# A change to a kernel

A Trainium2 kernel in raw Bass. Each change is traced through the code before it is run; then its result is given, and at the end why.

## The inputs

From the reference program:

~~~python
kernel_name = 'mk_macaron_d1_jaxref_r8_b293f8'
~~~

The reference program's inputs, by name, type and shape:

~~~text
L0_attn_x: float32 [2, 2048, 128]
L0_attn_rope_cos: float32 [508, 4]
L0_attn_rope_sin: float32 [508, 4]
L0_attn_wq: float32 [128, 128]
L0_attn_wk: float32 [128, 128]
L0_attn_wv: float32 [128, 128]
L0_attn_wo: float32 [128, 128]
L0_attn_q_norm_w: float32 [8]
L0_attn_k_norm_w: float32 [8]
L0_ffn_gate_w: float32 [8, 128]
L0_ffn_w_gate: float32 [8, 128, 176]
L0_ffn_w_up: float32 [8, 128, 176]
L0_ffn_w_down: float32 [8, 176, 128]
L0_ffn_sw_gate: float32 [128, 176]
L0_ffn_sw_up: float32 [128, 176]
L0_ffn_sw_down: float32 [176, 128]
L0_ffn_shared_gate_w: float32 [1, 128]
~~~

## The kernel

This version passes the check below. Parts that the changes do not touch are left out, as marked.

~~~python
from contextlib import ExitStack
# ... lines 2 to 7 stand in the diff
AX = mybir.AxisListType
P = 128
D = 128
BATCH, SEQ = 2, 2048
T = BATCH * SEQ
NT = T // P
BLK = 512
NB = T // BLK
# ... lines 16 to 21 stand in the diff
HEADS, HD = 16, 8
HD1 = HD + 1
BH = BATCH * HEADS
PATCH = 508
KT = SEQ // P
LN_EPS, RMS_EPS = 1e-5, 1e-6
BUFS = 3
PROBS = 4
PRIME = 1
PAIRS = [(0, 0), (0, 1), (0, 2), (1, 0), (1, 1), (2, 0)]
# ... lines 32 to 37 stand in the diff
def build(nc, x_in, rope_cos, rope_sin, wq, wk, wv, wo, q_norm_w, k_norm_w, gate_w, w_gate, w_up,
          w_down, sw_gate, sw_up, sw_down, shared_gate_w, c_ident, c_expert_rows, c_head_rows,
          c_dim_rows, c_pair_rows, c_head_mean, c_swap, c_rank, out):
    x_dram = x_in.rearrange("b (n p) d -> p (b n) d", p=P)
    out_dram = out.rearrange("b (n p) d -> p (b n) d", p=P)
    q_rows = nc.dram_tensor("q_rows", (BH, KR, SEQ), BF16).ap()
    k_rows = nc.dram_tensor("k_rows", (BH, KR, SEQ), BF16).ap()
    o_rows = nc.dram_tensor("o_rows", (BH, HD, SEQ), F32).ap()
    den_rows = nc.dram_tensor("den_rows", (BH, 1, SEQ), F32).ap()
    nc.disable_value_cache = True
    with ExitStack() as ctx:
        def sb(name, shape, dt=F32):
            return ctx.enter_context(nc.sbuf_tensor(name, shape, dt))
        def sem(name):
# ... lines 52 to 61 stand in the diff
        head_rows = sb("head_rows", [HEADS, P])
# ... lines 63 to 108 stand in the diff
        rows32 = tb("ld_rows32", [3 * (E + 1), CH * P])
        dim_rows = tb("ld_dim_rows", [HD, P])
        pair_rows = tb("ld_pair_rows", [HD // 2, 2, P])
        raw_nw = tb("ld_nw", [HD, 2])
        first_turned = P - (PATCH - (TPB - 1) * P)
        block = tmp.enter_context(nc.Block())
        @block.sync
        def _(sp):
            sp.dma_start(ident[:], g["c_ident"]).then_inc(consts, 16)
            for i, w in enumerate(("wq", "wk", "wv", "wo")):
# ... lines 119 to 126 left out
            sp.wait_ge(filled, 2)
            for i, t in enumerate(("rope_cos", "rope_sin")):
                head = P - first_turned
                sp.dma_start(raw_rope[first_turned:P, i, 0, :], g[t][0:head, :]).then_inc(consts, 16)
# ... lines 131 to 158 stand in the diff
            for i in range(4):
                pe.transpose(ps[:, i, 0:D], raw[:, i, :], ident[:]).then_inc(turned, 1)
            pe.transpose(ps[:, 4, 0:E + 1], raw_gate[:], ident[0:E + 1, 0:E + 1]).then_inc(turned, 1)
            pe.matmul(ps[:, 5, 0:2], dim_rows[:], raw_nw[:], start=True, stop=True).then_inc(turned, 1)
            for i in range(2):
# ... lines 164 to 277 stand in the diff
    exped = sem(tag + "_exped")
    split = sem(tag + "_split")
    turned = sem(tag + "_turned")
    kept = sem(tag + "_kept")
    NE = E + 1
    with ExitStack() as tmp:
        def tb(name, shape, dt=F32):
            return tmp.enter_context(nc.sbuf_tensor(f"{tag}_{name}", shape, dt))
        ex = tb("ex", [P, NT, E])
        ex9 = tb("ex9", [P, NT, 1])
        prob = tb("prob", [P, NT, E])
        key = tb("key", [P, NT, E])
        first = tb("first", [P, NT, E])
        both = tb("both", [P, NT, E])
        rest = tb("rest", [P, NT, E])
# ... lines 293 to 295 left out
        parts = tb("parts", [P, NT, 3, NE], BF16)
        block = tmp.enter_context(nc.Block())
# ... lines 298 to 336 left out
        def _(act):
            act.activation(ex9[:], logits[:, :, E:NE], ACT.Exp, scale=-1.0).then_inc(exped, 1)
            act.wait_ge(shifted, 1)
            act.activation(ex[:], ex[:], ACT.Exp).then_inc(exped, 1)
            for b in range(NB):
                act.wait_ge(turned, b + 1)
                act.activation(combT[:, b * BLK:(b + 1) * BLK],
                               ps[0:3 * NE, b % 2, :].bitcast(BF16)[:, 0:BLK], ACT.Copy).then_inc(kept, 1)
        @block.tensor
        def _(pe):
            pe.wait_ge(split, 1)
            for b in range(NB):
                if b >= 2:
                    pe.wait_ge(kept, b - 1)
                for j in range(TPB):
# ... lines 352 to 444 stand in the diff
                q_head, k_head, vals = head_buffers
                for i in range(BUFS):
                    pool.memset(q_head[i][:], 0.0)
                    pool.memset(k_head[i][:], 1.0)
                    pool.memset(vals[i][:, :, HD:32], 0.0).then_inc(zeroed, 1)
                pool.wait_ge(zeroed, BUFS)
                for i in range(BUFS):
                    pool.memset(vals[i][:, :, HD:HD1], 1.0)
        if out_dram is not None:
            @block.sync
            def _(sp):
                with sp.Fori(0, NB) as blk:
                    sp.wait_ge(added, blk + 1 + PRIME)
                    sp.dma_start(out_dram[:, bass.ds(blk * TPB, TPB), :],
                                 x[:, bass.ds(blk * TPB, TPB), :]).then_inc(stored, 16)
                sp.wait_ge(stored, 16 * NB)
def qkv_phase(nc, sem, ps, xnT, weights, norm_w, head_mean, swap, rope, ident, v, q_rows, k_rows):
    projected = sem("qk_projected")
# ... lines 463 to 465 left out
    rooted = sem("qk_rooted")
    raised = sem("qk_raised")
    normed = sem("qk_normed")
# ... lines 469 to 478 left out
    SLOTS = {j: [n for n, pair in enumerate(PAIRS) if pair[0] == j] for j in range(3)}
    KSLOTS = {j: [n for n, pair in enumerate(PAIRS) if pair[1] == j] for j in range(3)}
    with ExitStack() as tmp:
        def tb(name, shape, dt=F32):
            return tmp.enter_context(nc.sbuf_tensor("qk_" + name, shape, dt))
# ... lines 484 to 486 left out
        rstd = tb("rstd", [P, 2, BLK])
        qn = tb("qn", [P, 2, BLK])
        rot = tb("rot", [P, 2, BLK])
        r1 = tb("r1", [P, 2, BLK])
        parts = tb("parts", [P, 2, 3, BLK], BF16)
        vT = tb("vT", [P, BLK])
        block = tmp.enter_context(nc.Block())
        N_ROPE = 2 * 3
        @block.tensor
        def _(pe):
            prime(pe, meaned, v_turned)
            with pe.Fori(0, BATCH) as b:
                for n in range(BPS):
                    blk = b * BPS + n
# ... lines 501 to 508 stand in the diff
                    pe.wait_ge(v_kept, blk + 1 + PRIME)
                    pe.wait_ge(v_done, blk + PRIME)
                    for j in range(TPB):
                        last = pe.transpose(ps[:, 5, j * P:(j + 1) * P], vT[:, j * P:(j + 1) * P], ident[:])
                    last.then_inc(v_turned, 1)
                    if n == BPS - 1:
                        for i in range(2):
                            pe.wait_ge(normed, blk * 2 + i + 1)
                            pe.matmul(ps[:, 6 + i, :], swap[:], qn[:, i, :], start=True, stop=True).then_inc(swapped, 1)
        @block.scalar
        def _(act):
# ... lines 520 to 575 left out
        def _(sp):
            prime(sp, stored)
            with sp.Fori(0, BATCH) as b:
                for n in range(BPS):
                    blk = b * BPS + n
                    for i, (rows, slots) in enumerate(((q_rows, SLOTS), (k_rows, KSLOTS))):
                        heads = rows[bass.ds(b * HEADS, HEADS), :, n * BLK:(n + 1) * BLK]
                        for j in range(3):
                            if j < 2:
                                sp.wait_ge((part0, part1)[j], blk * 2 + i + 1 + (PRIME if j == 0 else 0))
                            else:
                                sp.wait_ge(split, blk * 4 + 2 * i + 2)
# ... lines 588 to 594 stand in the diff
    TURNS = BH - AHEAD
    assert TURNS % BUFS == 0 and STEPS % BUFS == 1
    qk_loaded = [sem(f"at_qk_loaded{i}") for i in range(BUFS)]
# ... lines 598 to 603 left out
    scored = sem("at_scored")
    exped = sem("at_exped")
    weighed = sem("at_weighed")
    values_placed = sem("at_values_placed")
    sums_kept = sem("at_sums_kept")
# ... lines 609 to 618 stand in the diff
        mparts = tb("mparts", [P, MR, KT], BF16)
        mrows = tb("mrows", [MR * KT, P], BF16)
        sums = tb("sums", [P, BLK])
        block = tmp.enter_context(nc.Block())
        S, M, O, X = 0, 3, 6, 7
        @block.gpsimd
        def _(pool):
            def place(h, i):
                head = v[:].rearrange("p b h t d -> p (b h) t d")[:, h, :, :]
                pool.tensor_copy(vals[i][:, :, 0:HD], head).then_inc(values_placed, 1)
# ... lines 629 to 652 left out
            def turn(h, i):
                place_maxima(h + 1, (i + 1) % BUFS)
                sp.wait_ge(weighed, (h + 1) * KT + PRIME)
                load(h + BUFS, i)
                store_sums(h)
# ... lines 658 to 689 left out
            def turn(h, i, last=False):
                for g in range(1, KT):
                    if not (isinstance(h, int) and h == 0 and g < PROBS):
                        act.wait_ge(weighed, h * KT + max(g - PROBS, -1) + 1 + PRIME)
                    exps(h, i, g)
                    if g == LAG + 2 and not last:
                        keep_maxima(h + 1)
                if not last:
                    act.wait_ge(weighed, (h + 1) * KT - PROBS + 1 + PRIME)
                    exps(h + 1, i + 1, 0)
                keep_sums(h)
# ... lines 701 to 726 left out
            def weigh(h, i, g):
                pe.wait_ge(exped, h * STEPS + (g + 1) * CHUNKS)
                if g == 0:
                    pe.wait_ge(values_placed, h + 1)
                    pe.wait_ge(sums_kept, h + PRIME)
                for c in range(CHUNKS):
                    last = pe.matmul(ps[32 * c:32 * c + 32, O, :], vals[i][:, g, :], prob[:, g % PROBS, c, :],
                                     start=(g == 0), stop=(g == KT - 1), skip_group_check=True)
                last.then_inc(weighed, 1)
# ... lines 736 to 770 left out
        def _(dve):
            def maxima(h, i):
# ... lines 773 to 779 left out
                dve.wait_ge(max_step, at + 1)
                dve.wait_ge(max_turned, h + PRIME)
                dve.tensor_copy(mparts[:, 0, :], neg[:]).then_inc(max_step, 1)
                dve.wait_ge(max_step, at + 2)
                dve.tensor_tensor(res[:], neg[:], mparts[:, 0, :], ALU.subtract).then_inc(max_step, 1)
                dve.wait_ge(max_step, at + 3)
                dve.tensor_copy(mparts[:, 1, :], res[:]).then_inc(max_step, 1)
                dve.wait_ge(max_step, at + 4)
                dve.tensor_tensor(mparts[:, 2, :], res[:], mparts[:, 1, :], ALU.subtract).then_inc(max_step, 1)
            with dve.Fori(0, TURNS // BUFS) as it:
                for i in range(BUFS):
# ... lines 791 to 797 stand in the diff
    divided = sem("op_divided")
    projected = sem("op_projected")
    added = sem("op_added")
    with ExitStack() as tmp:
        def tb(name, shape):
            return tmp.enter_context(nc.sbuf_tensor("op_" + name, shape, F32))
        o = tb("o", [P, 2, BLK])
        den = tb("den", [HEADS, 2, BLK])
        inv = tb("inv", [HEADS, 2, BLK])
        oT = tb("oT", [P, 2, BLK])
        block = tmp.enter_context(nc.Block())
        @block.sync
        def _(sp):
            with sp.Fori(0, BATCH) as b:
                for n in range(BPS):
                    blk, i = b * BPS + n, n % 2
                    if n >= 2:
                        sp.wait_ge(divided, blk - 1 + PRIME)
                    else:
                        sp.wait_ge(divided, b * BPS + PRIME)
                    cols = slice(n * BLK, (n + 1) * BLK)
                    heads = bass.ds(b * HEADS, HEADS)
                    sp.dma_start(o[:, i, :], o_rows[heads, :, cols]).then_inc(loaded[i], 16)
                    sp.dma_start(den[:, i, :], den_rows[heads, :, cols]).then_inc(loaded[i], 16)
        @block.vector
        def _(dve):
            prime(dve, divided)
            with dve.Fori(0, BATCH) as b:
                for n in range(BPS):
                    blk, i = b * BPS + n, n % 2
                    dve.wait_ge(loaded[i], (b * (BPS // 2) + n // 2 + 1) * 32)
                    dve.reciprocal(inv[:, i, :], den[:, i, :]).then_inc(inverted, 1)
                    dve.wait_ge(spread, blk + 1)
                    dve.tensor_tensor(oT[:, i, :], o[:, i, :], ps[:, i, :], ALU.mult).then_inc(divided, 1)
# ... lines 832 to 837 stand in the diff
                for n in range(BPS):
                    blk, i = b * BPS + n, n % 2
                    pe.wait_ge(inverted, blk + 1)
                    pe.matmul(ps[:, i, :], head_rows[:], inv[:, i, :], start=True, stop=True).then_inc(spread, 1)
                    pe.wait_ge(divided, blk + 1 + PRIME)
                    for j in range(TPB):
                        last = pe.matmul(ps[:, 2 + i, j * D:(j + 1) * D], oT[:, i, j * P:(j + 1) * P], woT[:],
                                         start=True, stop=True)
                    last.then_inc(projected, 1)
# ... lines 847 to 868 left out
def kernel(**inputs):
# ... lines 870 to 875 left out
    for name in _INS:
        a = _np.ascontiguousarray(inputs[name])
        arrays[f"in_{name}_dram"] = a
        args.append(nc.dram_tensor(f"in_{name}_dram", a.shape, _mybir.dt.from_np(a.dtype), kind="ExternalInput").ap())
    for name, a in _constants().items():
        arrays[f"const_{name}_dram"] = a
        args.append(nc.dram_tensor(f"const_{name}_dram", a.shape, _mybir.dt.from_np(a.dtype), kind="ExternalInput").ap())
    args.append(nc.dram_tensor("out_0_dram", (BATCH, SEQ, D), F32, kind="ExternalOutput").ap())
# ... lines 884 to 886 left out
~~~

## The check

Each version is built for the chip and then run in the instruction-level simulator with its race detector on. The run must end, and the outputs must be finite and agree with the reference within bounds. A version can fail by a data race, a semaphore race, a deadlock, NaN or inf, wrong values, a read of memory that it has not written, or a refusal by the build. The simulator fills memory that was never written with NaN and refuses most reads of bytes that still belong to an earlier tile.

## Change 1, to the kernel above

~~~diff
--- before.py
+++ after.py
@@ -2,6 +2,7 @@
 import concourse.bass as bass
 from concourse import mybir
 F32 = mybir.dt.float32
+F32R = mybir.dt.float32r
 BF16 = mybir.dt.bfloat16
 ALU = mybir.AluOpType
 ACT = mybir.ActivationFunctionType
@@ -16,6 +17,7 @@
 TPB = BLK // P
 BPS = SEQ // BLK
 E = 8
+NE2 = -(-(E + 1) // 2) * 2
 I = 176
 R = (E + 1) * I
 CH = -(-R // P)
@@ -32,6 +34,8 @@
 KR = len(PAIRS) * HD
 MR = 3
 MROW = 96
+HI, LO = 0, 1
+PASSES = [(HI, HI), (HI, LO), (LO, HI)]
 def prime(eng, *sems):
     for s in sems:
         eng.sem_inc(s, PRIME)
@@ -52,10 +56,11 @@
             return ctx.enter_context(nc.semaphore(name))
         ps = ctx.enter_context(nc.psum_tensor("ps", [P, 8, BLK], F32))
         x = sb("x", [P, NT, D])
-        xnT = sb("xnT", [P, T])
-        wgate = sb("wgate", [P, CH * P])
-        wup = sb("wup", [P, CH * P])
-        wdown = sb("wdown", [P, CH, D])
+        stats = sb("stats", [P, NT, 6])
+        xnT = [sb("xnT" + part, [P, T], F32R) for part in ("_hi", "_lo")]
+        wgate = [sb("wgate" + part, [P, CH * P], F32R) for part in ("_hi", "_lo")]
+        wup = [sb("wup" + part, [P, CH * P], F32R) for part in ("_hi", "_lo")]
+        wdown = [sb("wdown" + part, [P, CH, D], F32R) for part in ("_hi", "_lo")]
         ident = sb("ident", [P, P])
         identb = sb("identb", [P, P], BF16)
         expert_rows = sb("expert_rows", [3 * (E + 1), CH * P], BF16)
@@ -63,46 +68,50 @@
         head_mean = sb("head_mean", [P, P])
         swap = sb("swap", [P, P])
         rank = sb("rank", [P, E])
-        gateT = sb("gateT", [P, E + 1])
-        wqT = sb("wqT", [P, D])
-        wkT = sb("wkT", [P, D])
-        wvT = sb("wvT", [P, D])
+        gateT = [sb("gateT" + part, [P, NE2], F32R) for part in ("_hi", "_lo")]
+        wqT = [sb("wqT" + part, [P, D], F32R) for part in ("_hi", "_lo")]
+        wkT = [sb("wkT" + part, [P, D], F32R) for part in ("_hi", "_lo")]
+        wvT = [sb("wvT" + part, [P, D], F32R) for part in ("_hi", "_lo")]
         woT = sb("woT", [P, D])
         norm_w = sb("norm_w", [P, 2])
         rope = sb("rope", [P, 2, BLK])
         logits = sb("logits", [P, NT, E + 1])
         combT = sb("combT", [3 * (E + 1), T], BF16)
         v = sb("v", [P, BATCH, HEADS, KT, HD])
-        work = sb("work", [P, max(CH, PROBS * BPS) * BLK])
         q_head = [sb(f"q_head{i}", [P, SEQ], BF16) for i in range(BUFS)]
         k_head = [sb(f"k_head{i}", [P, SEQ], BF16) for i in range(BUFS)]
         vals = [sb(f"vals{i}", [P, KT, 32]) for i in range(BUFS)]
         load_phase(nc, sem, sb, locals())
-        norm_phase(nc, sem, "n1", ps, x, xnT, ident, gateT, logits)
+        norm_phase(nc, sem, "n1", ps, x, stats, xnT, ident, gateT, logits)
         routing_phase(nc, sem, "r1", ps, logits, rank, identb, combT)
-        expert_phase(nc, sem, "e1", ps, x, xnT, wgate, wup, wdown, expert_rows, combT, ident, work,
-                     None, (q_head, k_head, vals))
-        norm_phase(nc, sem, "n2", ps, x, xnT, ident, None, None)
+        expert_phase(nc, sem, "e1", ps, x, xnT, wgate, wup, wdown, expert_rows, combT, ident,
+                     stats=stats, head_buffers=(q_head, k_head, vals))
+        norm_phase(nc, sem, "n2", ps, x, stats, xnT, ident)
         qkv_phase(nc, sem, ps, xnT, (wqT, wkT, wvT), norm_w, head_mean, swap, rope, ident, v,
                   q_rows, k_rows)
-        attention_phase(nc, sem, ps, v, identb, work, q_head, k_head, vals, q_rows, k_rows, o_rows,
+        attention_phase(nc, sem, ps, v, identb, q_head, k_head, vals, q_rows, k_rows, o_rows,
                         den_rows)
-        output_phase(nc, sem, ps, x, woT, head_rows, o_rows, den_rows)
-        norm_phase(nc, sem, "n3", ps, x, xnT, ident, gateT, logits)
+        output_phase(nc, sem, ps, x, stats, woT, head_rows, o_rows, den_rows)
+        norm_phase(nc, sem, "n3", ps, x, stats, xnT, ident, gateT, logits)
         routing_phase(nc, sem, "r3", ps, logits, rank, identb, combT)
-        expert_phase(nc, sem, "e3", ps, x, xnT, wgate, wup, wdown, expert_rows, combT, ident, work,
-                     out_dram)
+        expert_phase(nc, sem, "e3", ps, x, xnT, wgate, wup, wdown, expert_rows, combT, ident,
+                     out_dram=out_dram)
 def load_phase(nc, sem, sb, g):
     ps, ident = g["ps"], g["ident"]
     loaded = sem("ld_loaded")
+    x_loaded = [sem(f"ld_x_loaded{i}") for i in range(4)]
+    w_loaded = [sem("ld_" + w) for w in ("wgate", "wup", "wdown")]
+    rounded = sem("ld_rounded")
     consts = sem("ld_consts")
     filled = sem("ld_filled")
     turned = sem("ld_turned")
     copied = sem("ld_copied")
+    lows = sem("ld_lows")
     with ExitStack() as tmp:
         def tb(name, shape, dt=F32):
             return tmp.enter_context(nc.sbuf_tensor(name, shape, dt))
         raw = tb("ld_raw", [P, 4, D])
+        raw_w = [tb("ld_raw_" + w, [P, CH * P]) for w in ("wgate", "wup", "wdown")]
         raw_gate = tb("ld_gate", [E + 1, D])
         raw_rope = tb("ld_rope", [P, 2, TPB, HD // 2])
         ropeT = tb("ld_ropeT", [HD // 2, 2, BLK])
@@ -131,28 +140,35 @@
                 sp.dma_start(raw_rope[:, i, 1:TPB, :],
                              g[t][head:PATCH, :].rearrange("(n p) d -> p n d", p=P)).then_inc(consts, 16)
             sp.wait_ge(consts, 16 * 16)
-            sp.wait_ge(loaded, 16 * 15)
+            sp.wait_ge(loaded, 16 * 4)
         @block.gpsimd
         def _(pool):
             n = NT // 4
             for i in range(4):
-                pool.dma_start(g["x"][:, i * n:(i + 1) * n, :], g["x_dram"][:, i * n:(i + 1) * n, :]).then_inc(loaded, 16)
-            pool.dma_start(g["wgate"][:, 0:E * I].rearrange("h (e i) -> h e i", e=E),
-                           g["w_gate"].rearrange("e h i -> h e i")).then_inc(loaded, 16)
-            pool.dma_start(g["wgate"][:, E * I:R], g["sw_gate"]).then_inc(loaded, 16)
-            pool.dma_start(g["wup"][:, 0:E * I].rearrange("h (e i) -> h e i", e=E),
-                           g["w_up"].rearrange("e h i -> h e i")).then_inc(loaded, 16)
-            pool.dma_start(g["wup"][:, E * I:R], g["sw_up"]).then_inc(loaded, 16)
+                pool.dma_start(g["x"][:, i * n:(i + 1) * n, :],
+                               g["x_dram"][:, i * n:(i + 1) * n, :]).then_inc(x_loaded[i], 16)
+            for i, (routed, shared) in enumerate((("w_gate", "sw_gate"), ("w_up", "sw_up"))):
+                pool.dma_start(raw_w[i][:, 0:E * I].rearrange("h (e i) -> h e i", e=E),
+                               g[routed].rearrange("e h i -> h e i")).then_inc(w_loaded[i], 16)
+                pool.dma_start(raw_w[i][:, E * I:R], g[shared]).then_inc(w_loaded[i], 16)
             full = E * I // P
             assert full * P == E * I and (CH - full - 1) * P < I <= (CH - full) * P
-            pool.dma_start(g["wdown"][:, 0:full, :],
-                           g["w_down"].rearrange("e i h -> (e i) h").rearrange("(c p) h -> p c h", p=P)).then_inc(loaded, 16)
-            pool.dma_start(g["wdown"][:, full, :], g["sw_down"][0:P, :]).then_inc(loaded, 16)
-            pool.dma_start(g["wdown"][0:I - P, full + 1, :], g["sw_down"][P:I, :]).then_inc(loaded, 16)
+            down = raw_w[2][:].rearrange("p (c d) -> p c d", c=CH)
+            pool.dma_start(down[:, 0:full, :],
+                           g["w_down"].rearrange("e i h -> (e i) h").rearrange("(c p) h -> p c h", p=P)).then_inc(w_loaded[2], 16)
+            pool.dma_start(down[:, full, :], g["sw_down"][0:P, :]).then_inc(w_loaded[2], 16)
+            pool.dma_start(down[0:I - P, full + 1, :], g["sw_down"][P:I, :]).then_inc(w_loaded[2], 16)
             pool.dma_start(g["head_rows"][:], g["c_head_rows"]).then_inc(loaded, 16)
             pool.dma_start(g["head_mean"][:], g["c_head_mean"]).then_inc(loaded, 16)
             pool.dma_start(g["swap"][:], g["c_swap"]).then_inc(loaded, 16)
             pool.dma_start(g["rank"][:], g["c_rank"]).then_inc(loaded, 16)
+        @block.scalar
+        def _(act):
+            act.wait_ge(filled, 2)
+            for i, w in enumerate(("wgate", "wup", "wdown")):
+                act.wait_ge(w_loaded[i], 16 * (2 if i < 2 else 3))
+                hi = g[w][HI][:] if i < 2 else g[w][HI][:].rearrange("p c d -> p (c d)")
+                act.activation(hi, raw_w[i][:], ACT.Copy).then_inc(rounded, 1)
         @block.tensor
         def _(pe):
             pe.wait_ge(consts, 16 * 16)
@@ -164,114 +180,144 @@
                 for n in range(TPB):
                     last = pe.transpose(ps[0:HD // 2, 6 + i, n * P:(n + 1) * P], raw_rope[:, i, n, :], ident[:])
                 last.then_inc(turned, 1)
+            pe.wait_ge(lows, 4)
             for i in range(2):
                 pe.wait_ge(copied, 7 + i)
                 pe.matmul(ps[:, i, :], pair_rows[:, i, :], ropeT[:, i, :], start=True, stop=True).then_inc(turned, 1)
         @block.vector
         def _(dve):
-            dve.memset(g["wgate"][:, R:], 0.0)
-            dve.memset(g["wup"][:, R:], 0.0)
+            dve.memset(raw_w[0][:, R:], 0.0)
+            dve.memset(raw_w[1][:, R:], 0.0)
+            dve.memset(raw_w[2][32:64, (CH - 1) * P:], 0.0)
+            dve.memset(raw_w[2][64:P, (CH - 1) * P:], 0.0)
+            for part in g["gateT"]:
+                dve.memset(part[:].bitcast(F32), 0.0)
             dve.memset(raw_rope[:, 0, :, :], 1.0).then_inc(filled, 1)
             dve.memset(raw_rope[:, 1, :, :], 0.0).then_inc(filled, 1)
             dve.wait_ge(turned, 6)
-            for i, w in enumerate(("wqT", "wkT", "wvT", "woT")):
-                dve.tensor_copy(g[w][:], ps[:, i, 0:D]).then_inc(copied, 1)
-            dve.tensor_copy(g["gateT"][:], ps[:, 4, 0:E + 1]).then_inc(copied, 1)
+            small = [(g[w], ps[:, i, 0:D]) for i, w in enumerate(("wqT", "wkT", "wvT"))]
+            small.append((g["gateT"], ps[:, 4, 0:E + 1]))
+            for parts, made in small:
+                dve.tensor_copy(parts[HI][:, 0:made.shape[-1]], made).then_inc(copied, 1)
+            dve.tensor_copy(g["woT"][:], ps[:, 3, 0:D]).then_inc(copied, 1)
             dve.tensor_scalar(g["norm_w"][:, 0:1], ps[:, 5, 0:1], float(HD) ** -0.5, None, ALU.mult).then_inc(copied, 1)
             for i in range(2):
                 dve.wait_ge(turned, 7 + i)
                 dve.tensor_copy(ropeT[:, i, :], ps[0:HD // 2, 6 + i, :]).then_inc(copied, 1)
+            dve.wait_ge(copied, 4)
+            for parts, made in small:
+                n = made.shape[-1]
+                dve.tensor_tensor(parts[LO][:, 0:n], made, parts[HI][:, 0:n].bitcast(F32), ALU.subtract).then_inc(lows, 1)
             dve.tensor_copy(g["norm_w"][:, 1:2], ps[:, 5, 1:2])
             dve.tensor_copy(g["identb"][:], ident[:])
             dve.tensor_copy(g["expert_rows"][:], rows32[:])
             for i in range(2):
                 dve.wait_ge(turned, 9 + i)
                 dve.tensor_copy(g["rope"][:, i, :], ps[:, i, :])
-def norm_phase(nc, sem, tag, ps, x, xnT, ident, gateT, logits):
-    made = sem(tag + "_made")
-    turned = [sem(f"{tag}_turned{i}") for i in range(2)]
-    kept = [sem(f"{tag}_kept{i}") for i in range(2)]
+            for n in range(NT):
+                if n % (NT // 4) == 0:
+                    dve.wait_ge(x_loaded[n // (NT // 4)], 16)
+                dve.bn_stats(g["stats"][:, n, :], g["x"][:, n, :])
+            for i, w in enumerate(("wgate", "wup", "wdown")):
+                dve.wait_ge(rounded, i + 1)
+                hi, lo = (a[:] if i < 2 else a[:].rearrange("p c d -> p (c d)") for a in g[w])
+                dve.tensor_tensor(lo, raw_w[i][:], hi.bitcast(F32), ALU.subtract)
+def norm_phase(nc, sem, tag, ps, x, stats, xnT, ident, gateT=None, logits=None):
+    step = sem(tag + "_step")
+    rooted = sem(tag + "_rooted")
+    normed = sem(tag + "_normed")
+    turned = sem(tag + "_turned")
+    rounded = sem(tag + "_rounded")
+    rest = sem(tag + "_rest")
     scored = sem(tag + "_scored")
-    scored_kept = sem(tag + "_scored_kept")
-    back = sem(tag + "_back")
-    back_kept = sem(tag + "_back_kept")
-    rooted = sem(tag + "_rooted")
-    STEPS = 2 * TPB + 8
+    kept = sem(tag + "_kept")
+    TURNED, SCORED, BANKS = 0, 4, 3
     with ExitStack() as tmp:
-        stats = tmp.enter_context(nc.sbuf_tensor(tag + "_stats", [P, 2, TPB, 6], F32))
-        tmp3 = tmp.enter_context(nc.sbuf_tensor(tag + "_tmp3", [P, 2, 3, TPB], F32))
-        mean = tmp.enter_context(nc.sbuf_tensor(tag + "_mean", [P, 2, TPB], F32))
-        std = tmp.enter_context(nc.sbuf_tensor(tag + "_std", [P, 2, TPB], F32))
-        rstd = tmp.enter_context(nc.sbuf_tensor(tag + "_rstd", [P, 2, TPB], F32))
-        xn = tmp.enter_context(nc.sbuf_tensor(tag + "_xn", [P, 2, TPB, D], F32))
-        lgT = tmp.enter_context(nc.sbuf_tensor(tag + "_lgT", [E + 1, BLK], F32))
+        def tb(name, shape):
+            return tmp.enter_context(nc.sbuf_tensor(f"{tag}_{name}", shape, F32))
+        total = tb("total", [P, NT])
+        diff = tb("diff", [P, NT])
+        within = tb("within", [P, NT])
+        mean = tb("mean", [P, NT])
+        between = tb("between", [P, NT])
+        spread = tb("spread", [P, NT])
+        var = tb("var", [P, NT])
+        std = tb("std", [P, NT])
+        rstd = tb("rstd", [P, NT])
+        xn = tb("xn", [P, 2, TPB, D])
         block = tmp.enter_context(nc.Block())
         @block.vector
         def _(dve):
-            with dve.Fori(0, NB // 2) as it:
-                for par in range(2):
-                    blk = it * 2 + par
-                    for j in range(TPB):
-                        dve.bn_stats(stats[:, par, j, :], x[:, blk * TPB + j, :]).then_inc(made, 1)
-                    even, odd = stats[:, par, :, 0:3], stats[:, par, :, 3:6]
-                    dve.wait_ge(made, blk * STEPS + TPB)
-                    dve.tensor_tensor(tmp3[:, par, 0, :], even[:, :, 1], odd[:, :, 1], ALU.add).then_inc(made, 1)
-                    dve.tensor_tensor(tmp3[:, par, 1, :], even[:, :, 1], odd[:, :, 1], ALU.subtract).then_inc(made, 1)
-                    dve.tensor_tensor(tmp3[:, par, 2, :], even[:, :, 2], odd[:, :, 2], ALU.add).then_inc(made, 1)
-                    dve.wait_ge(made, blk * STEPS + TPB + 3)
-                    dve.tensor_scalar(mean[:, par, :], tmp3[:, par, 0, :], 0.5, None, ALU.mult).then_inc(made, 1)
-                    dve.scalar_tensor_tensor(tmp3[:, par, 1, :], tmp3[:, par, 1, :], 0.25, tmp3[:, par, 1, :],
-                                             ALU.mult, ALU.mult).then_inc(made, 1)
-                    dve.tensor_scalar(tmp3[:, par, 2, :], tmp3[:, par, 2, :], 1.0 / D, LN_EPS, ALU.mult,
-                                      ALU.add).then_inc(made, 1)
-                    dve.wait_ge(made, blk * STEPS + TPB + 6)
-                    dve.tensor_tensor(std[:, par, :], tmp3[:, par, 1, :], tmp3[:, par, 2, :], ALU.add).then_inc(made, 1)
-                    dve.wait_ge(rooted, blk + 1)
-                    dve.reciprocal(rstd[:, par, :], std[:, par, :]).then_inc(made, 1)
-                    dve.wait_ge(made, blk * STEPS + TPB + 8)
-                    dve.wait_ge(turned[par], it + PRIME)
-                    for j in range(TPB):
-                        dve.tensor_scalar(xn[:, par, j, :], x[:, blk * TPB + j, :], mean[:, par, j:j + 1],
-                                          rstd[:, par, j:j + 1], ALU.subtract, ALU.mult).then_inc(made, 1)
+            even, odd = stats[:, :, 0:3], stats[:, :, 3:6]
+            dve.tensor_tensor(total[:], even[:, :, 1], odd[:, :, 1], ALU.add).then_inc(step, 1)
+            dve.tensor_tensor(diff[:], even[:, :, 1], odd[:, :, 1], ALU.subtract).then_inc(step, 1)
+            dve.tensor_tensor(within[:], even[:, :, 2], odd[:, :, 2], ALU.add).then_inc(step, 1)
+            dve.wait_ge(step, 3)
+            dve.scalar_tensor_tensor(between[:], diff[:], 0.25, diff[:], ALU.mult, ALU.mult).then_inc(step, 1)
+            dve.tensor_scalar(spread[:], within[:], 1.0 / D, LN_EPS, ALU.mult, ALU.add).then_inc(step, 1)
+            dve.tensor_scalar(mean[:], total[:], 0.5, None, ALU.mult).then_inc(step, 1)
+            dve.wait_ge(step, 6)
+            dve.tensor_tensor(var[:], between[:], spread[:], ALU.add).then_inc(step, 1)
+            dve.wait_ge(rooted, 1)
+            dve.reciprocal(rstd[:], std[:]).then_inc(step, 1)
+            dve.wait_ge(step, 8)
+            def low(b):
+                dve.wait_ge(rounded, b + 1)
+                cols = slice(b * BLK, (b + 1) * BLK)
+                dve.tensor_tensor(xnT[LO][:, cols], ps[:, TURNED + b % BANKS, :], xnT[HI][:, cols].bitcast(F32),
+                                  ALU.subtract).then_inc(rest, 1)
+            for b in range(NB):
+                if b >= 2:
+                    dve.wait_ge(turned, b - 1)
+                for j in range(TPB):
+                    n = b * TPB + j
+                    last = dve.tensor_scalar(xn[:, b % 2, j, :], x[:, n, :], mean[:, n:n + 1], rstd[:, n:n + 1],
+                                             ALU.subtract, ALU.mult)
+                last.then_inc(normed, 1)
+                if b >= 1:
+                    low(b - 1)
+            low(NB - 1)
         @block.tensor
         def _(pe):
-            prime(pe, *turned)
-            with pe.Fori(0, NB // 2) as it:
-                for par in range(2):
-                    blk = it * 2 + par
-                    pe.wait_ge(made, blk * STEPS + STEPS)
-                    pe.wait_ge(kept[par], it + PRIME)
-                    for j in range(TPB):
-                        last = pe.transpose(ps[:, par, j * P:(j + 1) * P], xn[:, par, j, :], ident[:])
-                    last.then_inc(turned[par], 1)
-                    if gateT is None:
-                        continue
-                    pe.wait_ge(kept[par], it + 1 + PRIME)
-                    pe.matmul(ps[0:E + 1, 2, :], gateT[:], xnT[:, bass.ds(blk * BLK, BLK)],
-                              start=True, stop=True).then_inc(scored, 1)
-                    pe.wait_ge(scored_kept, blk + 1)
-                    for j in range(TPB):
-                        last = pe.matmul(ps[:, 3, j * (E + 1):(j + 1) * (E + 1)], lgT[:, j * P:(j + 1) * P],
-                                         ident[0:E + 1, 0:E + 1], start=True, stop=True)
-                    last.then_inc(back, 1)
+            def route(b):
+                pe.wait_ge(rest, b + 1)
+                if b >= 2:
+                    pe.wait_ge(kept, b - 1)
+                for j in range(TPB):
+                    tokens = slice((b * TPB + j) * P, (b * TPB + j + 1) * P)
+                    for n, (xp, wp) in enumerate(PASSES):
+                        last = pe.matmul(ps[:, SCORED + b % 2, j * NE2:(j + 1) * NE2], xnT[xp][:, tokens], gateT[wp][:],
+                                         start=(n == 0), stop=(n == len(PASSES) - 1))
+                last.then_inc(scored, 1)
+            for b in range(NB):
+                pe.wait_ge(normed, b + 1)
+                if b >= BANKS:
+                    pe.wait_ge(rest, b - BANKS + 1)
+                for j in range(TPB):
+                    last = pe.transpose(ps[:, TURNED + b % BANKS, j * P:(j + 1) * P], xn[:, b % 2, j, :], ident[:])
+                last.then_inc(turned, 1)
+                if gateT is not None and b >= 2:
+                    route(b - 2)
+            if gateT is not None:
+                route(NB - 2)
+                route(NB - 1)
         @block.scalar
         def _(act):
-            prime(act, *kept)
-            with act.Fori(0, NB // 2) as it:
-                for par in range(2):
-                    blk = it * 2 + par
-                    act.wait_ge(made, blk * STEPS + TPB + 7)
-                    act.activation(std[:, par, :], std[:, par, :], ACT.Sqrt).then_inc(rooted, 1)
-                    act.wait_ge(turned[par], it + 1 + PRIME)
-                    act.activation(xnT[:, bass.ds(blk * BLK, BLK)], ps[:, par, :], ACT.Copy).then_inc(kept[par], 1)
-                    if gateT is None:
-                        continue
-                    act.wait_ge(scored, blk + 1)
-                    act.activation(lgT[:], ps[0:E + 1, 2, :], ACT.Copy).then_inc(scored_kept, 1)
-                    act.wait_ge(back, blk + 1)
-                    act.activation(logits[:, bass.ds(blk * TPB, TPB), :],
-                                   ps[:, 3, 0:TPB * (E + 1)].rearrange("p (n e) -> p n e", e=E + 1),
-                                   ACT.Copy).then_inc(back_kept, 1)
+            def keep(b):
+                act.wait_ge(scored, b + 1)
+                act.activation(logits[:, b * TPB:(b + 1) * TPB, :],
+                               ps[:, SCORED + b % 2, 0:TPB * NE2].rearrange("p (n e) -> p n e", e=NE2)[:, :, 0:E + 1],
+                               ACT.Copy).then_inc(kept, 1)
+            act.wait_ge(step, 7)
+            act.activation(std[:], var[:], ACT.Sqrt).then_inc(rooted, 1)
+            for b in range(NB):
+                act.wait_ge(turned, b + 1)
+                act.activation(xnT[HI][:, b * BLK:(b + 1) * BLK], ps[:, TURNED + b % BANKS, :], ACT.Copy).then_inc(rounded, 1)
+                if gateT is not None and b >= 3:
+                    keep(b - 3)
+            if gateT is not None:
+                for b in range(NB - 3, NB):
+                    keep(b)
 def routing_phase(nc, sem, tag, ps, logits, rank, identb, combT):
     step = sem(tag + "_step")
     shifted = sem(tag + "_shifted")
@@ -352,93 +398,155 @@
                     last = pe.transpose(ps[0:3 * NE, b % 2, :].bitcast(BF16)[:, j * P:(j + 1) * P],
                                         parts[:, b * TPB + j, :, :].rearrange("p a e -> p (a e)"), identb[:])
                 last.then_inc(turned, 1)
-def expert_phase(nc, sem, tag, ps, x, xnT, wgate, wup, wdown, expert_rows, combT, ident, work, out_dram,
-                 head_buffers=None):
+def expert_phase(nc, sem, tag, ps, x, xnT, wgate, wup, wdown, expert_rows, combT, ident, stats=None,
+                 head_buffers=None, out_dram=None):
     gated = sem(tag + "_gated")
     upped = sem(tag + "_upped")
     spread = sem(tag + "_spread")
     silued = sem(tag + "_silued")
     product = sem(tag + "_product")
-    hidden_ready = sem(tag + "_hidden")
+    weighted = sem(tag + "_weighted")
+    rounded = sem(tag + "_rounded")
+    hidden_ready = sem(tag + "_hidden_ready")
     summed = sem(tag + "_summed")
     summed_kept = sem(tag + "_summed_kept")
     turned = sem(tag + "_turned")
     added = sem(tag + "_added")
     stored = sem(tag + "_stored")
     zeroed = sem(tag + "_zeroed")
-    hidden = work[:, 0:CH * BLK].rearrange("p (c t) -> p c t", c=CH)
     rows = [min(P, R - c * P) for c in range(CH)]
+    SLOTS = 4
+    fours = 2 * CH - 3 * (-2 * CH % SLOTS)
+    slot = [n % SLOTS if n < fours else (n - fours) % 3 for n in range(2 * CH)]
+    assert fours >= 0 and fours % SLOTS == 0
     with ExitStack() as tmp:
-        silu = tmp.enter_context(nc.sbuf_tensor(tag + "_silu", [P, 2, BLK], F32))
-        prod = tmp.enter_context(nc.sbuf_tensor(tag + "_prod", [P, 2, BLK], F32))
-        yT = tmp.enter_context(nc.sbuf_tensor(tag + "_yT", [P, BLK], F32))
+        def tb(name, shape, dt=F32):
+            return tmp.enter_context(nc.sbuf_tensor(f"{tag}_{name}", shape, dt))
+        silu = tb("silu", [P, 2, BLK])
+        prod = tb("prod", [P, 2, BLK])
+        full = tb("full", [P, 2, BLK])
+        hidden = [tb("hidden" + part, [P, SLOTS, BLK], F32R) for part in ("_hi", "_lo")]
+        yT = tb("yT", [P, BLK])
         block = tmp.enter_context(nc.Block())
         GATE, UP, SPREAD, Y, YT = 0, 2, 4, 6, 7
+        def over_blocks(eng, first, turn):
+            first()
+            with eng.Fori(0, NB // 2 - 1) as it:
+                for par in range(2):
+                    turn(it * 2 + par, par, False)
+            turn(NB - 2, 0, False)
+            turn(NB - 1, 1, True)
         @block.tensor
         def _(pe):
-            with pe.Fori(0, NB // 2) as it:
-                for par in range(2):
-                    blk = it * 2 + par
-                    tokens = bass.ds(blk * BLK, BLK)
-                    def up(c):
-                        i, cols = (par + c) % 2, slice(c * P, (c + 1) * P)
-                        pe.matmul(ps[:, GATE + i, :], wgate[:, cols], xnT[:, tokens],
-                                  start=True, stop=True).then_inc(gated, 1)
-                        pe.matmul(ps[:, UP + i, :], wup[:, cols], xnT[:, tokens],
-                                  start=True, stop=True).then_inc(upped, 1)
-                        pe.matmul(ps[:, SPREAD + i, :], expert_rows[:, cols], combT[:, tokens],
-                                  start=True, stop=True).then_inc(spread, 1)
-                    def down(c):
-                        return pe.matmul(ps[:, Y, :], wdown[0:rows[c], c, :], hidden[0:rows[c], c, :],
-                                         start=(c == 0), stop=(c == CH - 1))
-                    up(0)
-                    up(1)
-                    for c in range(2, CH):
-                        pe.wait_ge(hidden_ready, blk * CH + c - 1)
-                        up(c)
-                        if c == 2:
-                            pe.wait_ge(summed_kept, blk + PRIME)
-                        down(c - 2)
-                    pe.wait_ge(hidden_ready, blk * CH + CH - 1)
-                    down(CH - 2)
-                    pe.wait_ge(hidden_ready, blk * CH + CH)
-                    down(CH - 1).then_inc(summed, 1)
-                    pe.wait_ge(summed_kept, blk + 1 + PRIME)
-                    pe.wait_ge(added, blk + PRIME)
-                    for j in range(TPB):
-                        last = pe.transpose(ps[:, YT, j * P:(j + 1) * P], yT[:, j * P:(j + 1) * P], ident[:])
-                    last.then_inc(turned, 1)
+            def up(blk, par, c):
+                n, i, cols = blk * CH + c, (par + c) % 2, slice(c * P, (c + 1) * P)
+                tokens = bass.ds(blk * BLK, BLK)
+                if not (isinstance(n, int) and n < 2):
+                    pe.wait_ge(weighted, n - 1)
+                for bank, w, done in ((GATE, wgate, gated), (UP, wup, upped)):
+                    for m, (wp, xp) in enumerate(PASSES):
+                        last = pe.matmul(ps[:, bank + i, :], w[wp][:, cols], xnT[xp][:, tokens],
+                                         start=(m == 0), stop=(m == len(PASSES) - 1))
+                    last.then_inc(done, 1)
+                pe.matmul(ps[:, SPREAD + i, :], expert_rows[:, cols], combT[:, tokens],
+                          start=True, stop=True).then_inc(spread, 1)
+            def down(blk, par, c):
+                pe.wait_ge(hidden_ready, blk * CH + c + 1)
+                if c == 0:
+                    pe.wait_ge(summed_kept, blk + PRIME)
+                at = slot[par * CH + c]
+                for m, (wp, hp) in enumerate(PASSES):
+                    last = pe.matmul(ps[:, Y, :], wdown[wp][0:rows[c], c, :], hidden[hp][0:rows[c], at, :],
+                                     start=(c == 0 and m == 0), stop=(c == CH - 1 and m == len(PASSES) - 1))
+                if c == CH - 1:
+                    last.then_inc(summed, 1)
+            def first():
+                for c in range(3):
+                    up(0, 0, c)
+                down(0, 0, 0)
+            def turn(blk, par, last):
+                for c in range(3, CH + 3):
+                    if c < CH:
+                        up(blk, par, c)
+                    elif not last:
+                        up(blk + 1, 1 - par, c - CH)
+                    if c - 2 < CH:
+                        down(blk, par, c - 2)
+                    elif not last:
+                        down(blk + 1, 1 - par, c - 2 - CH)
+                pe.wait_ge(summed_kept, blk + 1 + PRIME)
+                pe.wait_ge(added, blk + PRIME)
+                for j in range(TPB):
+                    tr = pe.transpose(ps[:, YT, j * P:(j + 1) * P], yT[:, j * P:(j + 1) * P], ident[:])
+                tr.then_inc(turned, 1)
+            over_blocks(pe, first, turn)
         @block.scalar
         def _(act):
+            def gate(blk, par, c):
+                i = (par + c) % 2
+                act.wait_ge(gated, blk * CH + c + 1)
+                act.activation(silu[:, i, :], ps[:, GATE + i, :], ACT.Silu).then_inc(silued, 1)
+            def round_hidden(blk, par, c):
+                act.wait_ge(weighted, blk * CH + c + 1)
+                act.activation(hidden[HI][:, slot[par * CH + c], :], full[:, (par + c) % 2, :], ACT.Copy).then_inc(rounded, 1)
+            def first():
+                gate(0, 0, 0)
+                gate(0, 0, 1)
+                round_hidden(0, 0, 0)
+            def turn(blk, par, last):
+                for c in range(1, CH + 1):
+                    if c + 1 < CH:
+                        gate(blk, par, c + 1)
+                    elif not last:
+                        gate(blk + 1, 1 - par, c + 1 - CH)
+                    if c < CH:
+                        round_hidden(blk, par, c)
+                    elif not last:
+                        round_hidden(blk + 1, 1 - par, 0)
+                act.wait_ge(summed, blk + 1)
+                act.activation(yT[:], ps[:, Y, :], ACT.Copy).then_inc(summed_kept, 1)
             prime(act, summed_kept)
-            with act.Fori(0, NB // 2) as it:
-                for par in range(2):
-                    blk = it * 2 + par
-                    for c in range(CH):
-                        i = (par + c) % 2
-                        act.wait_ge(gated, blk * CH + c + 1)
-                        act.activation(silu[:, i, :], ps[:, GATE + i, :], ACT.Silu).then_inc(silued, 1)
-                    act.wait_ge(summed, blk + 1)
-                    act.activation(yT[:], ps[:, Y, :], ACT.Copy).then_inc(summed_kept, 1)
+            over_blocks(act, first, turn)
         @block.vector
         def _(dve):
+            def weigh(blk, par, c):
+                n, i = blk * CH + c, (par + c) % 2
+                dve.wait_ge(silued, n + 1)
+                dve.wait_ge(upped, n + 1)
+                dve.tensor_tensor(prod[:, i, :], silu[:, i, :], ps[:, UP + i, :], ALU.mult).then_inc(product, 1)
+                dve.wait_ge(product, n + 1)
+                dve.wait_ge(spread, n + 1)
+                dve.tensor_tensor(full[:, i, :], prod[:, i, :], ps[:, SPREAD + i, :], ALU.mult).then_inc(weighted, 1)
+            def low(blk, par, c):
+                n, i, at = blk * CH + c, (par + c) % 2, slot[par * CH + c]
+                dve.wait_ge(rounded, n + 1)
+                dve.tensor_tensor(hidden[LO][:, at, :], full[:, i, :], hidden[HI][:, at, :].bitcast(F32),
+                                  ALU.subtract).then_inc(hidden_ready, 1)
+            def first():
+                weigh(0, 0, 0)
+                for c in range(2):
+                    weigh(0, 0, c + 1)
+                    low(0, 0, c)
+            def turn(blk, par, last):
+                for c in range(2, CH + 2):
+                    if c + 1 < CH:
+                        weigh(blk, par, c + 1)
+                    elif not last:
+                        weigh(blk + 1, 1 - par, c + 1 - CH)
+                    if c < CH:
+                        low(blk, par, c)
+                    elif not last:
+                        low(blk + 1, 1 - par, c - CH)
+                dve.wait_ge(turned, blk + 1)
+                tiles = x[:, bass.ds(blk * TPB, TPB), :].rearrange("p n d -> p (n d)")
+                dve.scalar_tensor_tensor(tiles, ps[:, YT, :], 0.5, tiles, ALU.mult, ALU.add).then_inc(added, 1)
+                if stats is not None:
+                    dve.wait_ge(added, blk + 1 + PRIME)
+                    for j in range(TPB):
+                        dve.bn_stats(stats[:, bass.ds(blk * TPB + j, 1), :].rearrange("p n s -> p (n s)"),
+                                     x[:, bass.ds(blk * TPB + j, 1), :].rearrange("p n d -> p (n d)"))
             prime(dve, added)
-            with dve.Fori(0, NB // 2) as it:
-                for par in range(2):
-                    blk = it * 2 + par
-                    for c in range(CH):
-                        i = (par + c) % 2
-                        dve.wait_ge(silued, blk * CH + c + 1)
-                        dve.wait_ge(upped, blk * CH + c + 1)
-                        dve.tensor_tensor(prod[:, i, :], silu[:, i, :], ps[:, UP + i, :],
-                                          ALU.mult).then_inc(product, 1)
-                        dve.wait_ge(product, blk * CH + c + 1)
-                        dve.wait_ge(spread, blk * CH + c + 1)
-                        dve.tensor_tensor(hidden[:, c, :], prod[:, i, :], ps[:, SPREAD + i, :],
-                                          ALU.mult).then_inc(hidden_ready, 1)
-                    dve.wait_ge(turned, blk + 1)
-                    tiles = x[:, bass.ds(blk * TPB, TPB), :].rearrange("p n d -> p (n d)")
-                    dve.scalar_tensor_tensor(tiles, ps[:, YT, :], 0.5, tiles, ALU.mult, ALU.add).then_inc(added, 1)
+            over_blocks(dve, first, turn)
         if head_buffers is not None:
             @block.gpsimd
             def _(pool):
@@ -501,8 +609,10 @@
                     pe.wait_ge(part0, blk * 2 + PRIME)
                     pe.wait_ge(v_kept, blk + PRIME)
                     for i in range(3):
-                        pe.matmul(ps[:, i, :], weights[i][:], xnT[:, bass.ds(blk * BLK, BLK)],
-                                  start=True, stop=True).then_inc(projected, 1)
+                        for m, (wp, xp) in enumerate(PASSES):
+                            last = pe.matmul(ps[:, i, :], weights[i][wp][:], xnT[xp][:, bass.ds(blk * BLK, BLK)],
+                                             start=(m == 0), stop=(m == len(PASSES) - 1))
+                        last.then_inc(projected, 1)
                     for i in range(2):
                         pe.wait_ge(squared, blk * 2 + i + 1)
                         pe.matmul(ps[:, 3 + i, :], head_mean[:], sq[:, i, :], start=True, stop=True).then_inc(meaned, 1)
@@ -588,7 +698,7 @@
                             for slot in slots[j]:
                                 sp.dma_start(heads[:, slot * HD:(slot + 1) * HD, :], parts[:, i, j, :]).then_inc(stored, 16)
             sp.wait_ge(stored, 16 * 2 * len(PAIRS) * NB + PRIME)
-def attention_phase(nc, sem, ps, v, identb, work, q, k, vals, q_rows, k_rows, o_rows, den_rows):
+def attention_phase(nc, sem, ps, v, identb, q, k, vals, q_rows, k_rows, o_rows, den_rows):
     CHUNKS = SEQ // BLK
     STEPS = KT * CHUNKS
     AHEAD, LAG = 2, 11
@@ -609,10 +719,10 @@
     sums_stored = sem("at_sums_stored")
     SUM_DMAS = 2 * CHUNKS
     VSTEPS = 5
-    prob = work[:, 0:PROBS * CHUNKS * BLK].rearrange("p (g c t) -> p g c t", g=PROBS, c=CHUNKS)
     with ExitStack() as tmp:
         def tb(name, shape, dt=F32):
             return tmp.enter_context(nc.sbuf_tensor("at_" + name, shape, dt))
+        prob = tb("prob", [P, PROBS, CHUNKS, BLK])
         mx = tb("mx", [P, KT, CHUNKS])
         neg = tb("neg", [P, KT])
         res = tb("res", [P, KT])
@@ -791,7 +901,7 @@
                     maxima(it * BUFS + i, i)
             for h in range(TURNS, BH):
                 maxima(h, h % BUFS)
-def output_phase(nc, sem, ps, x, woT, head_rows, o_rows, den_rows):
+def output_phase(nc, sem, ps, x, stats, woT, head_rows, o_rows, den_rows):
     loaded = [sem(f"op_loaded{i}") for i in range(2)]
     inverted = sem("op_inverted")
     spread = sem("op_spread")
@@ -832,6 +942,10 @@
                     dve.wait_ge(projected, blk + 1)
                     tiles = x[:, bass.ds(blk * TPB, TPB), :].rearrange("p n d -> p (n d)")
                     dve.tensor_tensor(tiles, ps[:, 2 + i, :], tiles, ALU.add).then_inc(added, 1)
+                    dve.wait_ge(added, blk + 1)
+                    for j in range(TPB):
+                        dve.bn_stats(stats[:, bass.ds(blk * TPB + j, 1), :].rearrange("p n s -> p (n s)"),
+                                     x[:, bass.ds(blk * TPB + j, 1), :].rearrange("p n d -> p (n d)"))
         @block.tensor
         def _(pe):
             with pe.Fori(0, BATCH) as b:
~~~

### Trace

**Step 1. The hunks in order.**
- Constants: `F32R`, `NE2 = 10`, `PASSES` with three (part, part) pairs.
- `build`: `stats` is added; `xnT`, `wgate`, `wup`, `wdown`, `gateT`, `wqT`, `wkT`, `wvT` become `_hi`/`_lo` F32R pairs; `work` goes.
- `load_phase`: staging buffers `raw_w[0..2]`, semaphores `x_loaded[0..3]`, `w_loaded[0..2]`, `rounded`, `lows`; a new scalar stream; new memsets, subtractions and `bn_stats` on the vector engine; `loaded` now counts 4 DMAs.
- `norm_phase`: unrolled; PSUM banks 0 to 2 for turned data, 4 and 5 for scores.
- `expert_phase`: software-pipelined over chunks, `hidden` in 4 slots, three-pass matmuls, `bn_stats` after the add.
- `qkv_phase`: three passes per projection.
- `attention_phase`: `prob` becomes a local buffer. `output_phase`: `bn_stats` after the add.

**Step 2. Space.** CH = ceil(1584/128) = 13. Persistent bytes per partition: x 16384, stats 768, xnT 32768, three weight pairs 39936, combT 8192, v 16384, q/k heads 24576, vals 6144, rope 4096, expert_rows 3328, and about 7 KiB of small ones: near 159.7 KB. The attention phase adds `prob` 32768 and a few KiB, near 196 KB. The load phase adds about 35 KB. The Trainium skill (SBUF) gives about 208 KiB usable, 212992 bytes. More than 5 KiB remains, so space is no issue on the printed buffers.

**Step 3. Load phase, semaphore counts.** The pool stream increments `loaded` for head_rows, head_mean, swap and rank: 4 × 16, matching `sp.wait_ge(loaded, 16 * 4)`. `w_loaded[0]` and `[1]` get 2 DMAs each and `w_loaded[2]` gets 3, matching `16 * (2 if i < 2 else 3)`. `copied`: three weights and gateT make 4, woT 5, norm_w 6, ropeT 7 and 8; the PE waits 7 and 8. `copied >= 4` covers the four HI parts before the subtractions. Banks 0 and 1 are overwritten by the pair_rows matmuls only after `pe.wait_ge(lows, 4)`, which follows the subtractions' reads of `ps[:, i, 0:D]`. These counts agree.

**Step 4. Load phase, who writes `raw_w`.** The activations read all of `raw_w[i][:]`, so the padding needs a writer. For gate and up, columns 0..1583 come from DMA and `raw_w[0][:, R:]` from memset: disjoint. For down, `full = 1408/128 = 11`. DMAs write chunks 0..10, then chunk 11 on all partitions, then

`pool.dma_start(down[0:I - P, full + 1, :], ...)`

which is partitions 0..47 of chunk 12, columns 1536..1663. The memsets are

`dve.memset(raw_w[2][32:64, (CH - 1) * P:], 0.0)` and the same for `[64:P]`,

which cover partitions 32..63 and 64..127 of columns 1536..1663. Do both writers touch the same bytes? Partitions 32..47, 512 bytes each, belong to both.

**Step 5. Is that pair ordered?** The memsets precede the two `filled` increments on the vector queue. Waiters on `filled` are `sp.wait_ge(filled, 2)` and the new `act.wait_ge(filled, 2)`. The pool stream is printed whole in the hunk: `n = NT // 4`, then DMA starts back to back, with no wait at all. The vector stream's first wait is `dve.wait_ge(turned, 6)`, after the memsets, and nothing it waits on earlier comes from `w_loaded`. The scalar wait only orders its read after both writers; it does not order the writers. So the DMA write and the memset write of partitions 32..47 run on different agents with no edge either way. If the memset lands later, 16 rows of the shared expert's down weight become zero. The DMA is ninth-plus on its queue, so the data is likely right in time, yet nothing guarantees it. The earlier kernel's memsets touched only gate/up columns from R on, so this overlap is new.

**Step 6. gateT padding.** `dve.memset(part[:].bitcast(F32), 0.0)` zeros all 10 columns; `tensor_copy` later writes 0..8. The copy waits for `turned`, whose transposes wait on constants that sp issues in part after `filled` 2, from memsets later on the same in-order queue. Column 9 is zero before the route matmuls. The bitcast means the padding is not written as F32R; the value zero needs no rounding, and the Trainium skill does not say whether a builder check objects.

**Step 7. Norm phase.** `step` runs 3, then 6, then var 7, ACT waits 7, `rooted`, rstd 8. xn slot b%2 is reused at b=2 after `turned >= 1`. Bank reuse at b=3 waits `rest >= 1`, after low(0) has read bank 0. Low(b-1) follows the normalisation of b. PE at b=3: needs normed 4, which DVE issues after low(1): rounded 2, turned 2, available. Route(b) waits rest b+1 and kept b-1; ACT keeps b-3 after turning b. At b=7 PE does route(5), which waits kept 4, blocks 0..3; ACT keeps block 3 after turned 7, already given. The last routes, 6 and 7, wait kept 5 and 6, served by the tail. No cycle.

**Step 8. Expert slots.** 2·CH = 26, `fours = 26 - 3*2 = 20`; slots 0..19 are mod 4, 20..25 are 0,1,2,0,1,2. The closest reuse is 3 apart (23 after 20, next pair's 0 after 23). `round_hidden(n)` waits `weighted` n+1, which waited `spread` n+1, from up(n). On the PE, up(n) follows down(n-3); the Trainium skill (TensorE) states matmuls complete in program order, so down(n-3) has finished reading. `full` is free because low(n-2), which waited `rounded`, precedes the `product` instruction of weigh(n), and weigh(n) waits for `product` n+1 before it writes `full`. `silu` is free since up(n) waits `weighted` n-1.

**Step 9. Expert progress at a block edge.** PE issues up(blk+1, 2) then down(blk+1, 0), which waits `summed_kept` for blk. ACT's copy needs only `summed` for blk plus gate(blk+1,1) and round(blk+1,0), both fed already. DVE's low(blk+1,1) needs ACT's next turn, reached after the copy, with no need of `turned`. Last block: guarded by `not last`. Progress holds. The local `bn_stats` follows `added >= blk + 1 + PRIME`.

**Step 10. Remaining phases.** The qkv passes accumulate with start on m=0 only, one bank each. `output_phase` waits `added >= blk + 1` before `bn_stats`; whether `added` is primed there is not printed as such. `prob` has the same size as before.

**Step 11. Weighing.** The certain fault is in the first block: two unordered writes to partitions 32..47 of `raw_w[2]`, columns 1536 on. It exists on every schedule, and a race detector should report it at the start of the run. The F32R operand rules are the only possible earlier stop, at build time, and no printed line shows a breach. The forecast is a data race.

Verdict before the run: it fails with a data race (chance of passing: 6 in 100).

### Result

The version failed with a data race.

~~~text
RaceCondition: Single-core race (core 0)
WRITE(ld_raw_wdown) without proper synchronization with prior op WRITE(ld_raw_wdown) which is DVE instruction #3, but this WRITE is only synchronized with DVE instructions through #0. The current op is SDMA packets on SWDGE queue 0 (qPoolDynamic) engines 0,1,2,3,4,5,6,7,8,9,10,11,12,13,14,15 (#10 on engine 0).
Prior Instruction I-123 : DVE Memset out=[dt.float32@ld_raw_wdown_set+54784:[[1664, 32], [1, 128]]] mode=Const constant=0 
Current Instruction I-83 :  PL DMACopy out=[dt.float32@ld_raw_wdown_set+1536:[[1664, 48], [1, 128]]] in=[dt.float32@in_L0_ffn_sw_down_dram_set+16384:[[128, 48], [1, 128]]] queue=qPoolDynamic mode=Copy oob_is_err=True cce_op=AluOpType.bypass single_packet=False ant_dge_precooked=False  update:S[ld_wdown]+=16
~~~

## Trying a fix

Steps 4 and 5 found it: the DVE memset at 54784 = 32 × 1664 + 1536 starts at partition 32, inside the 48 partitions of the DMACopy at 1536. Pool must wait for `filled` 2, which follows DVE instruction #3, before that one DMA.

~~~diff
--- before.py
+++ after.py
@@ -158,4 +158,5 @@
                            g["w_down"].rearrange("e i h -> (e i) h").rearrange("(c p) h -> p c h", p=P)).then_inc(w_loaded[2], 16)
             pool.dma_start(down[:, full, :], g["sw_down"][0:P, :]).then_inc(w_loaded[2], 16)
+            pool.wait_ge(filled, 2)
             pool.dma_start(down[0:I - P, full + 1, :], g["sw_down"][P:I, :]).then_inc(w_loaded[2], 16)
             pool.dma_start(g["head_rows"][:], g["c_head_rows"]).then_inc(loaded, 16)
~~~

The wait puts all of the memsets before the DMA, so partitions 32 to 47 end with the loaded weights. The vector queue reaches both `filled` increments without any wait, so no cycle arises, and no count or buffer changes. The other padding memsets are disjoint from their DMAs. What remains is a fault hidden later in the rewritten phases; the slot and bank counts recounted there hold, so passing is likely. Chance of passing: 86 in 100.

The patched version passed the check.

The run confirms the added order and found no second fault; the patched version was not run on a chip. The patch cures the fault. That DMA and the four behind it now wait for the memsets, those of `raw_rope` too.

"The other padding memsets are disjoint from their DMAs" holds for `raw_w`; the fills of `raw_rope` overlap theirs, ordered by `sp.wait_ge(filled, 2)`.

## Why change 1 failed

Two writers of the same bytes on different agents need an edge between themselves. The Trainium skill's architecture page says that engines synchronize only through semaphores and that unsynced concurrent access is a real hazard. Before the change no such edge was needed: `down` read only `wdown[0:rows[c], c, :]`, so the rest of the last chunk needed no zeros.

A chip is exposed too, though the memset would likely land first, since the DMA is the eleventh on its queue (not run).

The trace in hindsight. The forecast was right, by the true cause; steps 4 and 5 decided it.

Step 7 has a false detail: "kept 5 and 6, served by the tail". The condition `b >= 3` makes ACT run `keep(4)` inside the loop at b = 7, which gives `kept` 5; only 6 comes from the tail, `range(NB - 3, NB)`, blocks 5 to 7. The conclusion of no cycle is unaffected.

Step 5 is also wrong that the earlier kernel's memsets "touched only gate/up columns from R on": the two fills of `raw_rope` stand there too, as unchanged lines of the diff. The overlap in `raw_w[2]` is still new.

Step 10 left the priming of `added` open. The printed vector block of `output_phase` shows only `prime(dve, divided)`, and no other block of that phase primes `added`. Step 6's doubt about a builder check on the bitcast memset is settled for the build and simulator, since the patched version keeps that line and passed.

To carry over. When padding of a staging buffer is zeroed by one engine and a DMA fills part of the same rows, compute the partition and column ranges of both writes. If they share bytes, look for a wait, or a chain of waits, that orders one writer after the other: a wait held by the later reader does not order them.
